# A change to a kernel

A Trainium2 kernel in raw Bass. Each change is traced through the code before it is run; then its result is given, and at the end why.

## The inputs

From the reference program:

~~~python
kernel_name = 'mk_pixart_seq_d1_seqx_r4_915f68'
~~~

The reference program's inputs, by name, type and shape:

~~~text
x: float32 [4, 512, 256]
cond_1024: float32 [4, 256]
ctx_768: float32 [4, 512, 192]
L0_xcond_ln1_w: float32 [256]
L0_xcond_ln1_b: float32 [256]
L0_xcond_g1_w: float32 [256, 256]
L0_xcond_g1_b: float32 [256]
L0_xcond_b1_w: float32 [256, 256]
L0_xcond_b1_b: float32 [256]
L0_xcond_ln2_w: float32 [256]
L0_xcond_ln2_b: float32 [256]
L0_xcond_g2_w: float32 [256, 256]
L0_xcond_g2_b: float32 [256]
L0_xcond_b2_w: float32 [256, 256]
L0_xcond_b2_b: float32 [256]
L0_xcond_sa_wq: float32 [256, 1024]
L0_xcond_sa_wkv: float32 [256, 2048]
L0_xcond_sa_wo: float32 [1024, 256]
L0_xcond_sa_bo: float32 [256]
L0_xcond_ca_lnc_w: float32 [192]
L0_xcond_ca_lnc_b: float32 [192]
L0_xcond_ca_wq: float32 [256, 1024]
L0_xcond_ca_wkv: float32 [192, 2048]
L0_xcond_ca_wo: float32 [1024, 256]
L0_xcond_ca_bo: float32 [256]
L0_xcond_ff_w1: float32 [256, 1024]
L0_xcond_ff_b1: float32 [1024]
L0_xcond_ff_w2: float32 [1024, 256]
L0_xcond_ff_b2: float32 [256]
~~~

## The kernel

This version passes the check below. Parts that the changes do not touch are left out, as marked.

~~~python
import concourse.bass as bass
from concourse import mybir
from contextlib import ExitStack
F32 = mybir.dt.float32
F32R = mybir.dt.float32r
ALU = mybir.AluOpType
ACT = mybir.ActivationFunctionType
AX = mybir.AxisListType
NB = 4
N = 512
TT = N // 128
D = 256
KT = D // 128
DC = 192
CK = DC // KT
DH = 64
H = 16
NP = H // 2
FF = 4 * D
FT = FF // 128
EPS = 1e-5
QKV = 3 * 128
WQKV = KT * QKV
WPACK = WQKV + D
PAIRS = 2 * NP * NB
QUADS = PAIRS // 2
JOBS = 2 * QUADS
SCALE = DH ** -0.5
LOADS = (5, 11)
def build(nc, x_d, ctx_d, pack_d, cond_d, ada_d, cols_d, ctxln_d, rows_d, w1_d, w2_d, rope_d, out_d):
    stack = ExitStack()
    with stack:
        attention_only = ExitStack()
        def sb(name, shape, dt=F32, where=stack):
            return where.enter_context(nc.sbuf_tensor(name, shape, dt))
        def sem(name):
            return stack.enter_context(nc.semaphore(name))
# ... lines 38 to 56 left out
        def asb(name, shape, dt=F32):
            return sb(name, shape, dt, attention_only)
# ... lines 59 to 74 left out
        ones = asb("ones", [128, DH])
        av = asb("av", [128, N])
        inv = asb("inv", [128, N])
        o_hi = asb("o_hi", [128, 2, N], F32R)
        o_lo = asb("o_lo", [128, 2, N], F32R)
        ctx_in = asb("ctx_in", [128, TT, DC])
        ctx_ln = asb("ctx_ln", [128, KT, 2, KT])
        attention_only.close()
# ... lines 83 to 95 left out
        def tmp_of(j):
            return probs[:, 2:4, :, :] if j == 1 else tmp
        def eo_of(j):
            return acc[:, 1, :, :] if j == 1 else eo
        ps = stack.enter_context(nc.psum_tensor("ps", [128, 8, N], F32))
        def is_pair(g):
            return 0 <= g < PAIRS
        def is_quad(u):
            return 0 <= u < QUADS
        def is_job(j):
            return 0 <= j < JOBS
        def is_wide(u):
            return QUADS // 2 <= u < QUADS - 1
        def v_ps(u, tt):
            if is_wide(u):
                return ps[:, ((6, 7), (2, 3))[tt % 2][tt // 2], 0:D]
            return ps[:, (3 if u == QUADS - 1 else 5) + tt // 2, tt % 2 * D:(tt % 2 + 1) * D]
        def v_half(u, part):
            if is_wide(u):
                return slice(part, TT, 2), (ps[:, 6:8, 0:D], ps[:, 2:4, 0:D])[part]
            bank = (3 if u == QUADS - 1 else 5) + part
            return slice(2 * part, 2 * part + 2), ps[:, bank, :].rearrange("p (t d) -> p t d", t=2)
        def sum_ps(g):
            return ps[:, {PAIRS - 1: 6, PAIRS - 4: 4}.get(g, 0), :]
        def av_ps(g):
            return ps[:, 5 if g == PAIRS - 3 else 1, :]
        ada_ps = (ps[:, 0, :], ps[:, 1, :])
        last_ps = (ps[:, 7, :], ps[:, 6, :])
        def is_rest(j):
            return j % 2 == 0 and j >= JOBS // 2
        def out_ps(u, r):
            if u == QUADS - 1:
                return last_ps[r]
            return ps[:, (3 if is_job(2 * u + 6) and is_rest(2 * u + 6) else 5, 6)[r], :]
        def job_ps(j, e):
            return ps[:, (0, 2)[e] if j == 2 else (4 if is_rest(j) or is_wide((j - 3) // 2) else 3) + e, :]
        def hid_ps(f):
            return ps[:, (f + 3) % 4, :]
        def ln_ps(n, r):
            return ps[:, (6 if n >= LAST - 1 else 2, 7)[r], :]
        def score_ps(i):
            return ps[:, 2 * (i % 2):2 * (i % 2) + 2, :]
        def peak_ps(i):
            return ps[:, 4 + 2 * (i % 2):6 + 2 * (i % 2), :]
# ... lines 140 to 160 left out
        ln_split = sem("ln_split")
        biased = sem("biased")
        w_loaded = sem("w_loaded")
        w_high = sem("w_high")
        w_split = sem("w_split")
        projected = sem("projected")
        roped = sem("roped")
# ... lines 168 to 173 left out
        maxed = sem("maxed")
        max_landed = sem("max_landed")
        v_projected = sem("v_projected")
        v_kept = [sem(f"v_kept{r}") for r in range(2)]
# ... lines 178 to 189 left out
        o_high = sem("o_high")
        o_low = sem("o_low")
        o_projected = sem("o_projected")
        o_added = sem("o_added")
# ... lines 194 to 205 left out
        X, C = 0, 1
# ... lines 207 to 210 left out
        LAST = len(order) - 1
        def norm_of(kind, sublayer, b):
            return NB + b if kind == C else (b, 2 * NB + b, 3 * NB + b)[sublayer]
# ... lines 214 to 221 left out
        stats_in = {at[0]: n for n, at in norm_at.items()}
# ... lines 223 to 226 left out
        bias_in.update({13: 0, 15: 1, 18: 2, 21: 3})
        bias_in.pop(PAIRS - 2)
        bias_in[PAIRS - 1] = norm_of(X, 2, 0)
        v_in = {2 * u - 1: u for u in range(QUADS - 1)}
        v_in[PAIRS - 4] = QUADS - 1
        STATS = 2 * TT + 1
        STEPS = 6
        ADA_STEPS = 4 * KT
        place = (1, 0, 2, 3)
        split_in = {8 * w + dp: (w + 1, m) for w in range(NP - 1) for m, dp in zip((1, 0, 2, 3), (3, 4, 6, 9))}
        def source(n):
            kind, b, _ = order[n]
            return (x[:, b, :, :], 128) if kind == X else (ctx_in[:, :, :], 128)
        def quad(u):
            w, b = divmod(u, NB)
            return w, b, w // (NP // 2)
        def loads_until(w):
            return 16 * sum(LOADS[i // (NP // 2)] for i in range(w + 1))
        def refine_rstd(eng, n):
            eng.wait_ge(ln_guess, 2 * n + 2)
            eng.tensor_tensor(newton[:, :], rstd[:, :], rstd[:, :], ALU.mult).then_inc(ln_newton, 1)
            eng.wait_ge(ln_newton, STEPS * n + 1)
            eng.tensor_tensor(newton[:, :], newton[:, :], var_eps[:, :], ALU.mult).then_inc(ln_newton, 1)
            eng.wait_ge(ln_newton, STEPS * n + 2)
            eng.tensor_scalar(newton[:, :], newton[:, :], -0.5, 1.5, ALU.mult, ALU.add).then_inc(ln_newton, 1)
            eng.wait_ge(ln_newton, STEPS * n + 3)
            eng.tensor_tensor(rstd[:, :], newton[:, :], rstd[:, :], ALU.mult).then_inc(ln_newton, 1)
            eng.wait_ge(ln_newton, STEPS * n + 4)
            eng.tensor_tensor(newton[:, :], mean_var[:, :, 0], rstd[:, :], ALU.mult).then_inc(ln_newton, 1)
            eng.wait_ge(ln_newton, STEPS * n + 5)
            eng.tensor_scalar(centre[:, :], newton[:, :], -1.0, None, ALU.mult).then_inc(ln_newton, 1)
        def norm_split(eng, n, r):
            kind, b, _ = order[n]
            rows = source(n)[1]
            high, low = (xn_hi, xn_lo) if kind == X else (ctx_hi, ctx_lo)
            eng.wait_ge(ln_scaled, 2 * n + r + 1)
            eng.tensor_tensor(low[0:rows, b, r, :], y[0:rows, r, :], high[0:rows, b, r, :], ALU.subtract)\
               .then_inc(ln_split, 1)
# ... lines 265 to 279 left out
        def _(sp):
            def load_weights(w):
                raw = w_raw.rearrange("p m (k a c) -> p m k a c", k=KT, a=2)
                for a in range(2):
                    pack = pack_d[2 * w + a]
                    if w < NP // 2:
                        for kt in range(KT):
                            sp.dma_start(raw[:, 0:3, kt, a, :],
                                         pack[:, kt * QKV:(kt + 1) * QKV].rearrange("p (m c) -> p m c", m=3))\
                              .then_inc(w_loaded, 16)
                    else:
                        sp.dma_start(raw[:, 0, :, a, :], pack[:, 0:KT * 128].rearrange("p (k c) -> p k c", k=KT))\
                          .then_inc(w_loaded, 16)
                        first, second = KT * 128, KT * 128 + 256
                        for rows, kt, src, at in ((slice(0, CK), 0, slice(0, CK), first),
                                                  (slice(CK, 128), 0, slice(0, 128 - CK), second),
                                                  (slice(0, 64), 1, slice(128 - CK, CK), second),
                                                  (slice(64, 128), 1, slice(128 - CK, CK), second)):
                            sp.dma_start(raw[rows, 1:3, kt, a, :],
                                         pack[src, at:at + 256].rearrange("p (m c) -> p m c", m=2))\
                              .then_inc(w_loaded, 16)
                sp.dma_start(w_raw[:, 3, :].rearrange("p (a c) -> p a c", a=2),
                             pack_d[2 * w:2 * w + 2, :, WQKV:WPACK].rearrange("a p c -> p a c"))\
                  .then_inc(w_loaded, 16)
            def load_ctx(b):
                sp.dma_start(ctx_in[:, :, :], ctx_d[b].rearrange("(t p) d -> p t d", p=128)).then_inc(ctx_loaded, 16)
            def load_ctx_ln():
                for rows, r, src in ((slice(0, CK), 0, slice(0, CK)), (slice(CK, 128), 0, slice(0, 128 - CK)),
                                     (slice(0, 64), 1, slice(128 - CK, CK)), (slice(64, 128), 1, slice(128 - CK, CK))):
                    sp.dma_start(ctx_ln[rows, r, :, :], ctxln_d[src]).then_inc(ctx_ln_in, 16)
            def land(j):
                u, k = j // 2, 1 - j % 2
                sp.wait_ge(rotated, 2 * j + 2)
                for a in range(2):
                    g = 2 * u + a
                    if g >= 4:
                        sp.wait_ge(scored, 4 * (g - 4) + 4)
                    sp.dma_start(raw_qk[:, g % 4, k, :], eo_of(j)[64 * a:64 * a + 64, :, :]).then_inc(landed[a], 16)
            def land_max(g):
                sp.wait_ge(maxed, 4 * g + 4)
                if g == 0:
                    sp.wait_ge(const_ready, 6)
                else:
                    sp.wait_ge(scored, 4 * (g - 1) + 4)
                for h in range(2):
                    sp.dma_start(max_rows[DH * h:DH * h + 1, :].bitcast(F32), neg_max[:, g % 2, h, :])\
                      .then_inc(max_landed, 16)
            def load_x(b):
                sp.dma_start(x[:, b, :, :], x_d[b].rearrange("(t p) d -> p t d", p=128)).then_inc(x_in[b], 16)
            load_x(0)
            load_weights(0)
            load_x(1)
            load_x(2)
            land(0)
            land(1)
# ... lines 335 to 339 left out
            for p in range(PAIRS):
# ... lines 341 to 345 left out
                    load_ctx_ln()
                if p % 8 == 1 and p // 8 < NP - 1:
                    w = p // 8
                    sp.wait_ge(w_split, 4 * w + 4)
                    load_weights(w + 1)
                n = rows_in_period.get(p)
                if n is not None and order[n][0] == C and order[n][1] + 1 < NB:
                    sp.wait_ge(ln_rows, TT * (n + 1))
                    load_ctx(order[n][1] + 1)
                if p == PAIRS - 6:
                    sp.wait_ge(w_split, 4 * NP)
                    sp.dma_start(w1_raw[:, :, :], w1_d).then_inc(ffw_loaded, 16)
                if p == PAIRS - 4:
                    sp.wait_ge(rotated, 2 * JOBS)
                    sp.dma_start(w2_raw[:, :, :], w2_d).then_inc(ffw2_loaded, 16)
            for b in range(NB):
                for r in range(2):
# ... lines 363 to 389 left out
            def rotate(j):
                pool.wait_ge(roped, 2 * j + 2)
                if j == 0:
                    pool.wait_ge(rope_turned, 1)
                else:
                    pool.wait_ge(landed[0], 16 * j)
                    pool.wait_ge(landed[1], 16 * j)
                pool.tensor_tensor(eo[:, 0, :], tmp[:, 0, 0, :], tmp[:, 1, 1, :], ALU.subtract).then_inc(rotated, 1)
                pool.tensor_tensor(eo[:, 1, :], tmp[:, 0, 1, :], tmp[:, 1, 0, :], ALU.add).then_inc(rotated, 1)
# ... lines 399 to 450 left out
        def _(act):
# ... lines 452 to 459 left out
            def guess_rstd(n):
                act.wait_ge(ln_step, STATS * (n + 1))
                act.activation(rstd[:, :], var_eps[:, :], ACT.Ln).then_inc(ln_guess, 1)
                act.wait_ge(ln_guess, 2 * n + 1)
                act.activation(rstd[:, :], rstd[:, :], ACT.Exp, scale=-0.5).then_inc(ln_guess, 1)
            def keep_ctx_ln():
                act.wait_ge(ctx_ln_in, 64)
                act.copy(ctx_ln[CK:128, 0, :, 0:1], ctx_ln[CK:128, 0, :, 1:2]).then_inc(ctx_ln_kept, 1)
            def norm_rows(n):
                src, rows = source(n)
                act.wait_ge(ln_newton, STEPS * (n + 1))
                if n > 0:
                    act.wait_ge(ln_split, 2 * n)
                for tt in range(TT):
                    if order[n][0] == C:
                        act.activation(z[:, tt, DC:D], src[:, tt, 128:DC], ACT.Identity, bias=centre[:, tt:tt + 1],
                                       scale=rstd[:, tt:tt + 1])
                    act.activation(z[:, tt, 0:src.shape[-1]], src[:, tt, :], ACT.Identity, bias=centre[:, tt:tt + 1],
                                   scale=rstd[:, tt:tt + 1]).then_inc(ln_rows, 1)
# ... lines 479 to 489 left out
                act.activation(y[0:rows, r, :], turned_rows, ACT.Identity, bias=shift, scale=scale)
                act.activation(high, turned_rows, ACT.Identity, bias=shift, scale=scale).then_inc(ln_scaled, 1)
            def split_weights(w, m):
                act.wait_ge(w_loaded, loads_until(w))
                if w > 0:
                    last = NB * w - 1
                    if m == 0:
                        act.wait_ge(projected, 4 * last + 4)
                    elif m == 1:
                        act.wait_ge(projected, 4 * last + 2)
                    elif m == 2:
                        act.wait_ge(v_projected, 2 * last + 2)
                    else:
                        act.wait_ge(o_projected, 2 * last + 2)
                if m < 2:
                    for kt in range(KT):
                        c = slice(kt * D, (kt + 1) * D)
                        copied = act.copy(w_hi[:, m, c].rearrange("p (e a f) -> p e a f", e=2, a=4),
                                          w_raw[:, m, c].rearrange("p (a e f) -> p e a f", e=2, a=4))
                    copied.then_inc(w_high, 1)
                else:
                    act.copy(w_hi[:, m, :], w_raw[:, m, :]).then_inc(w_high, 1)
            def exp(g, i):
                act.wait_ge(scored, 4 * g + i + 1)
                if g > 0:
                    act.wait_ge(averaged, 4 * (g - 1) + i + 1)
                    act.wait_ge(added, 3 * (g - 1) + max(i, 1))
                act.activation(probs[:, i, :, :], score_ps(i), ACT.Exp, scale=SCALE).then_inc(exped, 1)
            def guess_inverse(g):
                act.wait_ge(summed, g + 1)
                if g > 0:
                    act.wait_ge(inverted, g)
                act.activation(inv[:, :], sum_ps(g), ACT.Ln).then_inc(logged, 1)
                act.wait_ge(logged, g + 1)
                act.activation(inv[:, :], inv[:, :], ACT.Exp, scale=-1.0).then_inc(guessed, 1)
            def high_qk(g):
                act.wait_ge(landed[g % 2], 16 * (2 * (g // 2) + 2))
                if g >= 2:
                    act.wait_ge(scored, 4 * (g - 2) + 4)
                act.copy(hi[:, g % 2, :, :], raw_qk[:, g % 4, :, :]).then_inc(qk_high, 1)
            def keep_av(g):
                act.wait_ge(averaged, 4 * g + 4)
                if g > 0:
                    act.wait_ge(o_ready, g)
                act.copy(av[:, :], av_ps(g)).then_inc(av_kept, 1)
            def high_o(g):
                act.wait_ge(o_ready, g + 1)
                if g >= 2:
                    act.wait_ge(o_projected, 2 * (g // 2))
                act.copy(o_hi[:, g % 2, :], sum_ps(g)).then_inc(o_high, 1)
            def keep_v(u, part):
                act.wait_ge(v_projected, 2 * u + part + 1)
                if u >= 2:
                    act.wait_ge(averaged, 4 * (2 * u - 3) + 4)
                tokens, banks = v_half(u, part)
                act.copy(v[:, u % 2, tokens, :], banks).then_inc(v_kept[part], 1)
            def split_ffw(m, c):
                cut = slice(c * N, (c + 1) * N)
                if m == 0:
                    act.wait_ge(v_projected, 2 * QUADS)
                    act.wait_ge(ffw_loaded, 16)
                    high, raw = w1_hi.rearrange("p k f -> p (k f)"), w1_raw.rearrange("p k f -> p (k f)")
                else:
                    act.wait_ge(ffw2_loaded, 16)
                    high, raw = w2_hi.rearrange("p k f -> p (k f)"), w2_raw.rearrange("p k f -> p (k f)")
                act.copy(high[:, cut], raw[:, cut]).then_inc(ffw_high, 1)
            def period(p):
                u = p // 2
                if is_pair(p):
                    for i in range(TT):
                        exp(p, i)
                if is_pair(p + 2):
                    high_qk(p + 2)
                if is_pair(p - 1):
                    guess_inverse(p - 1)
                if p in rows_in_period:
                    norm_rows(rows_in_period[p])
                if p == 5:
                    keep_ctx_ln()
                if p in split_in:
                    split_weights(*split_in[p])
                if is_pair(p - 1):
                    high_o(p - 1)
# ... lines 573 to 619 left out
            def gelu(b, f):
                act.wait_ge(hid_mm, 8 * b + f + 1)
                act.activation(hid_ps(f), hid_ps(f), ACT.Gelu,
                               bias=cols[:, 8 * KT + f:8 * KT + f + 1]).then_inc(hid_ready, 1)
# ... lines 624 to 650 left out
        def _(pe):
# ... lines 652 to 660 left out
            def turn_rope():
                pe.wait_ge(const_ready, 6)
                pe.wait_ge(rope_wide, 2)
                for s in range(2):
                    for tt in range(TT):
                        mm = pe.transpose(ps[:, 5 + s, tt * 128:(tt + 1) * 128],
                                          eo[:, s, tt * 128:(tt + 1) * 128], ident[:, :])
                mm.then_inc(rope_turned, 1)
            def parts(out, a_hi, a_lo, b_hi, b_lo, first=True, last=True):
                pe.matmul(out, a_hi, b_hi, start=first, stop=False)
                pe.matmul(out, a_hi, b_lo, start=False, stop=False)
                return pe.matmul(out, a_lo, b_hi, start=False, stop=last)
            def norm(n, r):
# ... lines 674 to 680 left out
                elif n == 2:
                    pe.wait_ge(*((roped, 6), (maxed, 4))[r])
                out = ln_ps(n, r)
                for tt in range(TT):
                    mm = pe.transpose(out[0:rows, tt * 128:(tt + 1) * 128],
                                      z[:, tt, r * rows:(r + 1) * rows], ident[:, :])
                mm.then_inc(ln_turned, 1)
            def project(j):
                u, k = j // 2, 1 - j % 2
                w, b, phase = quad(u)
                whole = not is_rest(j)
                if whole:
                    pe.wait_ge(w_split, 4 * w + place[k] + 1)
                    pe.wait_ge(ln_split, 2 * norm_of(X, phase, b) + 2)
                a_hi, a_lo = (xn_hi, xn_lo) if whole else (ctx_hi, ctx_lo)
                for e in range(2):
                    if j == 1:
                        pe.wait_ge(roped, e + 1)
                    for kt in range(KT if whole else 1):
                        c = slice(kt * 256 + e * 128, kt * 256 + (e + 1) * 128)
                        mm = parts(job_ps(j, e), w_hi[:, k, c], w_lo[:, k, c], a_hi[:, b, kt, :], a_lo[:, b, kt, :],
                                   whole and kt == 0, not whole or kt == KT - 1)
                    mm.then_inc(projected, 1)
            halves = (slice(0, 64), slice(64, 128))
            def project_rest(j):
                w, b, _ = quad(j // 2)
                pe.wait_ge(maxed, 4 * (j - 3) + 3)
                pe.wait_ge(w_split, 4 * w + 1)
                pe.wait_ge(ln_split, 2 * norm_of(C, 1, b) + 2)
                for n, (w_, a_) in enumerate(((w_hi, ctx_hi), (w_hi, ctx_lo), (w_lo, ctx_hi))):
                    for e, half in enumerate(halves):
                        c = slice(256 + e * 128, 256 + (e + 1) * 128)
                        pe.matmul(job_ps(j, e), w_[half, 1, c], a_[half, b, 1, :], start=(n == 0), stop=False)
            def project_3(e, kt):
                if e == 0 and kt == 0:
                    pe.wait_ge(w_split, 2)
                    pe.wait_ge(ln_split, 4)
                if e == 1 and kt == 0:
                    pe.wait_ge(maxed, 3)
                c = slice(kt * 256 + e * 128, kt * 256 + (e + 1) * 128)
                mm = parts(job_ps(3, e), w_hi[:, 0, c], w_lo[:, 0, c], xn_hi[:, 1, kt, :], xn_lo[:, 1, kt, :],
                           kt == 0, kt == 1)
                if kt == 1:
                    mm.then_inc(projected, 1)
            def project_v(u):
                w, b, phase = quad(u)
                pe.wait_ge(w_split, 4 * w + 3)
                if u == 0:
                    pe.wait_ge(rope_kept, 1)
                a_hi, a_lo = (ctx_hi, ctx_lo) if phase == 1 else (xn_hi, xn_lo)
                for tt in (0, 2, 1, 3) if is_wide(u) else range(TT):
                    cut = slice(tt * 128, (tt + 1) * 128)
                    first = is_wide(u) or tt % 2 == 0
                    for kt in range(1 if phase == 1 else KT):
                        c = slice(kt * 256, (kt + 1) * 256)
                        for n, (a_, w_) in enumerate(((a_hi, w_hi), (a_hi, w_lo), (a_lo, w_hi))):
                            mm = pe.matmul(v_ps(u, tt), a_[:, b, kt, cut], w_[:, 2, c],
                                           start=first and kt == 0 and n == 0, stop=(phase == 0 and kt == KT - 1 and n == 2),
                                           skip_group_check=True)
                    if phase == 0 and tt % 2 == 1:
                        mm.then_inc(v_projected, 1)
            def project_v_rest(u):
                b = quad(u)[1]
                for t in range(2):
                    for n, (a_, w_) in enumerate(((ctx_hi, w_hi), (ctx_hi, w_lo), (ctx_lo, w_hi))):
                        for r, half in enumerate(halves):
                            cut = slice((2 * r + t) * 128, (2 * r + t + 1) * 128)
                            mm = pe.matmul(v_ps(u, 2 * r + t), a_[half, b, 1, cut], w_[half, 2, 256:512],
                                           start=False, stop=(n == 2), skip_group_check=True)
                            if n == 2 and (t == 1 if not is_wide(u) else r == 1):
                                mm.then_inc(v_projected, 1)
            def project_out(u, r):
                w = quad(u)[0]
                if r == 0:
                    pe.wait_ge(o_low, 2 * u + 2)
                    pe.wait_ge(w_split, 4 * w + 4)
                out = out_ps(u, r)
                for t in range(2):
                    cut = slice((2 * r + t) * 128, (2 * r + t + 1) * 128)
                    for a in range(2):
                        c = slice(a * D, (a + 1) * D)
                        mm = parts(out[:, t * D:(t + 1) * D], o_hi[:, a, cut], o_lo[:, a, cut],
                                   w_hi[:, 3, c], w_lo[:, 3, c], a == 0, a == 1)
                mm.then_inc(o_projected, 1)
            def left_in(p, banks):
                u = p // 2
                if p % 2 == 0 and is_quad(u - 1):
                    for r in range(2):
                        if (3 if is_job(p + 4) and is_rest(p + 4) else 5, 6)[r] in banks:
                            pe.wait_ge(o_added, 2 * (u - 1) + r + 1)
                if p in v_in:
                    held = ((6, 7), (2, 3)) if is_wide(v_in[p]) else ((3,), (4,)) if v_in[p] == QUADS - 1 else ((5,), (6,))
                    for part in range(2):
                        if any(bank in banks for bank in held[part]):
                            pe.wait_ge(v_kept[part], v_in[p] + 1)
            def score(g, kt):
                if g == 0 and kt == 0:
                    pe.wait_ge(ada_step, 2 * ADA_STEPS)
                    pe.wait_ge(roped, 6)
                if g == 0 and kt == 1:
                    pe.wait_ge(ln_scaled, 5)
                    pe.wait_ge(roped, 7)
                if kt == 0:
                    if g == 1:
                        pe.wait_ge(qk_low_1, 1)
                    else:
                        pe.wait_ge(qk_low, max(g, 1))
                    pe.wait_ge(max_landed, 32 * (g + 1))
                    if g > 0 and g != PAIRS - 2:
                        pe.wait_ge(av_kept, g)
                    if g > 1 and g != PAIRS - 2:
                        pe.wait_ge(o_low, g - 1)
                if kt == 1:
                    left_in(g - 1, (2, 3))
                if kt == 1 and g - 1 in turned_in:
                    pe.wait_ge(ln_scaled, 2 * turned_in[g - 1] + 1)
                if kt >= 2:
                    pe.wait_ge(exped, 4 * g + kt - 1)
                cut = slice(kt * 128, (kt + 1) * 128)
                out = score_ps(kt)
                half = (slice(0, DH), slice(DH, 128))
                q_hi, k_hi = hi[:, g % 2, 0, :], hi[:, g % 2, 1, :]
                q_lo, k_lo = lo[:, g % 4, 0, :], lo[:, g % 4, 1, :]
                for h in range(2):
                    pe.matmul(out[:, h, :], pick[half[h], :], max_rows[half[h], :], start=True, stop=False)
                for h in range(2):
                    pe.matmul(out[:, h, :], k_hi[half[h], cut], q_hi[half[h], :], start=False, stop=False)
                for h in range(2):
                    pe.matmul(out[:, h, :], k_hi[half[h], cut], q_lo[half[h], :], start=False, stop=False)
                for h in range(2):
                    mm = pe.matmul(out[:, h, :], k_lo[half[h], cut], q_hi[half[h], :], start=False, stop=True)
                mm.then_inc(scored, 1)
            def peak(g, i):
                p = g - 1
                if i == 0:
                    pe.wait_ge(qk_high, g + 1)
                    if p >= 0 and is_job(p + 3):
                        pe.wait_ge(roped, 2 * (p + 3) + 2)
                if g == 0 and i == 0:
                    pe.wait_ge(roped, 4)
                    pe.wait_ge(v_kept[0], 1)
                if g == 0 and i == 1:
                    pe.wait_ge(v_kept[1], 1)
                    pe.wait_ge(ln_scaled, 4)
                if i < 2:
                    left_in(p - 1, ((4, 5), (6, 7))[i])
                    if i == 0 and p == PAIRS - 2:
                        pe.wait_ge(o_low, PAIRS - 3)
                        pe.wait_ge(av_kept, PAIRS - 2)
                    if g == 1 and i == 1:
                        pe.wait_ge(ln_scaled, 6)
                    if i == 1 and p - 1 in turned_in:
                        pe.wait_ge(ln_scaled, 2 * turned_in[p - 1] + 2)
                else:
                    pe.wait_ge(maxed, 4 * g + i - 1)
                cut = slice(i, N, TT)
                out = peak_ps(i)
                for h in range(2):
                    half = slice(DH * h, DH * h + DH)
                    mm = pe.matmul(out[:, h, :], hi[half, g % 2, 0, cut], hi[half, g % 2, 1, :], start=True, stop=True)
                mm.then_inc(peaked, 1)
            def total(g):
                pe.wait_ge(added, 3 * g + (3 if g < PAIRS - 1 else 1))
                if g == PAIRS - 4:
                    pe.wait_ge(maxed, 4 * (g + 2) + 3)
                elif is_pair(g + 1):
                    pe.wait_ge(exped, 4 * (g + 1) + 3)
                else:
                    pe.wait_ge(o_added, 2 * (QUADS - 1))
                    pe.wait_ge(last_added, 1)
                for h in range(2):
                    out = sum_ps(g)[DH * h:DH * h + DH, :]
                    mm = pe.matmul(out, ones[:, :], acc[:, g % 2, h, :], start=True, stop=g < PAIRS - 1)
                    if g == PAIRS - 1:
                        mm = pe.matmul(out, ones[:, :], tmp[:, 0, h, :], start=False, stop=True)
                mm.then_inc(summed, 1)
            def average(g, kt):
# ... lines 858 to 864 left out
                for h in range(2):
                    c = a * 128 + h * DH
                    mm = pe.matmul(av_ps(g)[DH * h:DH * h + DH, :], v[:, u % 2, kt, c:c + DH], probs[:, kt, h, :],
                                   start=(kt == 0), stop=(kt == TT - 1))
                mm.then_inc(averaged, 1)
            def period(p):
                u = p // 2
                for i in range(TT):
                    if is_pair(p):
                        score(p, i)
                    if is_pair(p + 1):
                        peak(p + 1, i)
                if is_job(p + 4) and is_rest(p + 4):
                    project_rest(p + 4)
                if is_pair(p - 1):
                    total(p - 1)
                if is_pair(p):
                    for kt in range(TT):
                        average(p, kt)
                if is_pair(p + 1):
                    pe.wait_ge(maxed, 4 * (p + 1) + 4)
                if p in turned_in:
                    norm(turned_in[p], 0)
                    norm(turned_in[p], 1)
                if is_job(p + 4):
                    project(p + 4)
                if p in v_in:
                    project_v(v_in[p])
                if p % 2 == 0 and is_quad(u - 1):
                    project_out(u - 1, 0)
                    project_out(u - 1, 1)
                if p in v_in and quad(v_in[p])[2] == 1:
                    project_v_rest(v_in[p])
            def warm(count):
                pe.wait_ge(const_ready, 6)
                for _ in range(count):
                    pe.matmul(ps[:, 1, :], pick[:, :], max_rows[:, :], start=True, stop=True)
# ... lines 902 to 961 left out
                def blocks(first, last):
                    for f in range(first, last):
                        if f + 3 < FT:
                            hidden(f + 3)
                        down(f)
# ... lines 967 to 999 left out
        def _(dve):
            def gamma(a, kt, beta=0):
                at = ((2 * a + beta) * KT + kt) * NB
                return ada_ps[a][:, at:at + NB]
            def col(j, kt):
                return cols[:, j * KT + kt:j * KT + kt + 1]
# ... lines 1006 to 1023 left out
            def norm_stats(n):
                kind, b, _ = order[n]
                src = source(n)[0]
                if kind == C:
                    dve.wait_ge(ctx_loaded, 16 * (b + 1))
                elif n < NB:
                    dve.wait_ge(x_in[b], 16)
                else:
                    sublayer = (n - NB) // NB
                    dve.wait_ge(o_added, 2 * (NB * (NP // 2 * sublayer - 1) + b) + 2)
                for tt in range(TT):
                    dve.bn_stats(stats[:, tt, :], src[:, tt, :]).then_inc(ln_step, 1)
            def norm_means(n):
                dve.wait_ge(ln_step, STATS * n + TT)
                if n > 0:
                    dve.wait_ge(ln_rows, TT * n)
                for tt in range(TT):
                    dve.bn_aggr(mean_var[:, tt, :], stats[:, tt, :]).then_inc(ln_step, 1)
                dve.wait_ge(ln_step, STATS * n + 2 * TT)
                dve.tensor_scalar(var_eps[:, :], mean_var[:, :, 1], EPS, None, ALU.add).then_inc(ln_step, 1)
            def peak(g, i):
                dve.wait_ge(peaked, 4 * g + i + 1)
                if i == 0 and g > 1:
                    dve.wait_ge(max_landed, 32 * (g - 1))
                dve.tensor_reduce(neg_max[:, g % 2, :, i], peak_ps(i), AX.X, ALU.max, negate=True).then_inc(maxed, 1)
# ... lines 1049 to 1056 left out
                dve.tensor_tensor(o_ps, o_ps, av[:, :], ALU.mult).then_inc(o_ready, 1)
            def low_o(g):
                dve.wait_ge(o_high, g + 1)
                dve.tensor_tensor(o_lo[:, g % 2, :], sum_ps(g), o_hi[:, g % 2, :], ALU.subtract).then_inc(o_low, 1)
            def low_qk(g):
                dve.wait_ge(qk_high, g + 1)
                dve.tensor_tensor(lo[:, g % 4, :, :], raw_qk[:, g % 4, :, :], hi[:, g % 2, :, :], ALU.subtract)\
                   .then_inc(qk_low, 1)
            def rotate(j, e):
                dve.wait_ge(projected, 2 * j + e + 1)
                if j == 0:
                    dve.wait_ge(rope_kept, 1)
                elif j > 1 and e == 0:
                    dve.wait_ge(rotated, 2 * j)
                dve.tensor_tensor(tmp_of(j)[:, e, :, :], job_ps(j, e).unsqueeze(1).broadcast_to([128, 2, N]), rope[:, :, :],
                                  ALU.mult).then_inc(roped, 1)
            def turn(j):
                dve.wait_ge(roped, 2 * j + 2)
                dve.wait_ge(rotated, 2 * j)
                t = tmp_of(j)
                dve.tensor_tensor(eo_of(j)[:, 0, :], t[:, 0, 0, :], t[:, 1, 1, :], ALU.subtract).then_inc(rotated, 1)
                dve.tensor_tensor(eo_of(j)[:, 1, :], t[:, 0, 1, :], t[:, 1, 0, :], ALU.add).then_inc(rotated, 1)
            def add_out(u, r):
                _, b, phase = quad(u)
                if r == 0 and u >= 2 * NB:
                    dve.wait_ge(biased, NB * phase + b + 1)
                dve.wait_ge(o_projected, 2 * u + r + 1)
                rows = x[:, b, 2 * r:2 * r + 2, :]
                out = out_ps(u, r)
                dve.tensor_tensor(rows, out.rearrange("p (t d) -> p t d", d=D), rows, ALU.add)\
                   .then_inc(o_added, 1)
            def split_ffw(m):
                dve.wait_ge(ffw_high, 4 * m + 4)
                high, low, raw = ((w1_hi, w1_lo, w1_raw), (w2_hi, w2_lo, w2_raw))[m]
                dve.tensor_tensor(low[:, :, :], raw[:, :, :], high[:, :, :], ALU.subtract).then_inc(ffw_split, 1)
            def add_last_probs():
                dve.wait_ge(exped, 4 * PAIRS)
                dve.tensor_tensor(tmp[:, 0, :, :], probs[:, 2, :, :], probs[:, 3, :, :], ALU.add).then_inc(last_added, 1)
            def period(p):
                u = p // 2
                if is_pair(p + 1):
                    for i in range(TT):
                        peak(p + 1, i)
                if is_pair(p + 2):
                    low_qk(p + 2)
                if p == PAIRS - 3:
                    norm_stats(stats_in[p])
                if is_pair(p - 1):
# ... lines 1105 to 1112 left out
                    low_o(p - 1)
                if p == PAIRS - 2:
                    split_ffw(0)
                if is_job(p + 4):
                    rotate(p + 4, 0)
                    rotate(p + 4, 1)
                if p % 2 == 0 and is_quad(u - 1):
                    add_out(u - 1, 0)
                    add_out(u - 1, 1)
                if p == PAIRS - 2:
                    split_ffw(1)
            norm_stats(0)
# ... lines 1125 to 1151 left out
            def split_hid(b, f):
                dve.wait_ge(hid_ready, 8 * b + f + 1)
                if f >= 4:
                    dve.wait_ge(y_step, 8 * b + f - 3)
                dve.tensor_copy(hid_hi[:, f % 4, :], hid_ps(f)).then_inc(hid_rounded, 1)
                dve.wait_ge(hid_rounded, 8 * b + f + 1)
                dve.tensor_tensor(hid_lo[:, f % 4, :], hid_ps(f), hid_hi[:, f % 4, :], ALU.subtract)\
                   .then_inc(hid_split, 1)
# ... lines 1160 to 1195 left out
def kernel(**inputs):
# ... lines 1197 to 1199 left out
    def get(name):
        return np.asarray(inputs[name if name in inputs else "L0_xcond_" + name])
    def by_rows(a, tiles):
        return a.reshape(tiles, -1, a.shape[-1]).transpose(1, 0, 2)
    def pairs(a, apart):
        a = a.reshape(-1, NP, 2, DH // 2, 2) if apart else a.reshape(-1, NP, 2, 2, DH // 2)
        if apart:
            a = a.transpose(0, 1, 2, 4, 3)
        return a.reshape(-1, NP, 128).transpose(1, 0, 2)
    mid = H * DH
    pack = np.zeros((2 * NP, 128, WPACK), np.float32)
    for first, kind in ((0, "sa"), (NP, "ca")):
# ... lines 1212 to 1240 left out
    args = [nc.dram_tensor(n, a.shape, mybir.dt.from_np(a.dtype), kind="ExternalInput").ap()
            for n, a in arrays.items()]
    out = nc.dram_tensor("out", (NB, N, D), F32, kind="ExternalOutput").ap()
# ... lines 1244 to 1246 left out
~~~

## The check

Each version is built for the chip and then run in the instruction-level simulator with its race detector on. The run must end, and the outputs must be finite and agree with the reference within bounds. A version can fail by a data race, a semaphore race, a deadlock, NaN or inf, wrong values, a read of memory that it has not written, or a refusal by the build. The simulator fills memory that was never written with NaN and refuses most reads of bytes that still belong to an earlier tile.

## Change 1, to the kernel above

~~~diff
--- before.py
+++ after.py
@@ -27,6 +27,7 @@
 JOBS = 2 * QUADS
 SCALE = DH ** -0.5
 LOADS = (5, 11)
+SWAPPED = range(36, 56)
 def build(nc, x_d, ctx_d, pack_d, cond_d, ada_d, cols_d, ctxln_d, rows_d, w1_d, w2_d, rope_d, out_d):
     stack = ExitStack()
     with stack:
@@ -75,8 +76,8 @@
         ones = asb("ones", [128, DH])
         av = asb("av", [128, N])
         inv = asb("inv", [128, N])
-        o_hi = asb("o_hi", [128, 2, N], F32R)
-        o_lo = asb("o_lo", [128, 2, N], F32R)
+        o_hi = asb("o_hi", [128, 3, N], F32R)
+        o_lo = asb("o_lo", [128, 3, N], F32R)
         ctx_in = asb("ctx_in", [128, TT, DC])
         ctx_ln = asb("ctx_ln", [128, KT, 2, KT])
         attention_only.close()
@@ -106,13 +107,16 @@
             return 0 <= j < JOBS
         def is_wide(u):
             return QUADS // 2 <= u < QUADS - 1
+        def wide_banks(u, part):
+            return ((4, 2) if 2 * u - 2 in SWAPPED else (6, 2))[part]
         def v_ps(u, tt):
             if is_wide(u):
-                return ps[:, ((6, 7), (2, 3))[tt % 2][tt // 2], 0:D]
+                return ps[:, wide_banks(u, tt % 2) + tt // 2, 0:D]
             return ps[:, (3 if u == QUADS - 1 else 5) + tt // 2, tt % 2 * D:(tt % 2 + 1) * D]
         def v_half(u, part):
             if is_wide(u):
-                return slice(part, TT, 2), (ps[:, 6:8, 0:D], ps[:, 2:4, 0:D])[part]
+                bank = wide_banks(u, part)
+                return slice(part, TT, 2), ps[:, bank:bank + 2, 0:D]
             bank = (3 if u == QUADS - 1 else 5) + part
             return slice(2 * part, 2 * part + 2), ps[:, bank, :].rearrange("p (t d) -> p t d", t=2)
         def sum_ps(g):
@@ -124,11 +128,16 @@
         def is_rest(j):
             return j % 2 == 0 and j >= JOBS // 2
         def out_ps(u, r):
-            if u == QUADS - 1:
-                return last_ps[r]
-            return ps[:, (3 if is_job(2 * u + 6) and is_rest(2 * u + 6) else 5, 6)[r], :]
+            return last_ps[r] if u == QUADS - 1 else ps[:, 5 + r, :]
+        def job_bank(j, e):
+            if j == 2:
+                return (0, 2)[e]
+            p = j - 4
+            if p in SWAPPED and is_rest(j):
+                return 6 + e
+            return (4 if p >= QUADS - 1 and p % 2 == 1 and p not in SWAPPED else 3) + e
         def job_ps(j, e):
-            return ps[:, (0, 2)[e] if j == 2 else (4 if is_rest(j) or is_wide((j - 3) // 2) else 3) + e, :]
+            return ps[:, job_bank(j, e), :]
         def hid_ps(f):
             return ps[:, (f + 3) % 4, :]
         def ln_ps(n, r):
@@ -161,6 +170,7 @@
         ln_split = sem("ln_split")
         biased = sem("biased")
         w_loaded = sem("w_loaded")
+        wo_loaded = sem("wo_loaded")
         w_high = sem("w_high")
         w_split = sem("w_split")
         projected = sem("projected")
@@ -227,13 +237,22 @@
         bias_in.update({13: 0, 15: 1, 18: 2, 21: 3})
         bias_in.pop(PAIRS - 2)
         bias_in[PAIRS - 1] = norm_of(X, 2, 0)
-        v_in = {2 * u - 1: u for u in range(QUADS - 1)}
+        v_in = {2 * u - 1: u for u in range(QUADS - 1) if 2 * u - 1 not in SWAPPED and 2 * u - 2 not in SWAPPED}
+        v_in.update({2 * u - 2: u for u in range(QUADS) if 2 * u - 2 in SWAPPED})
         v_in[PAIRS - 4] = QUADS - 1
+        out_in = {2 * u + 2: u for u in range(QUADS - 1) if 2 * u + 2 not in SWAPPED}
+        out_in.update({2 * u + 3: u for u in range(QUADS) if 2 * u + 3 in SWAPPED})
         STATS = 2 * TT + 1
         STEPS = 6
         ADA_STEPS = 4 * KT
         place = (1, 0, 2, 3)
-        split_in = {8 * w + dp: (w + 1, m) for w in range(NP - 1) for m, dp in zip((1, 0, 2, 3), (3, 4, 6, 9))}
+        split_in = {}
+        for w in range(NP - 1):
+            swapped = 8 * w + 6 in SWAPPED
+            split_in[8 * w + 3] = (w + 1, 1)
+            split_in[8 * w + 4] = (w + 1, 0)
+            split_in[8 * w + (5 if swapped else 6)] = (w + 1, 2)
+            split_in[8 * w + (10 if swapped and 8 * w + 10 in SWAPPED else 9)] = (w + 1, 3)
         def source(n):
             kind, b, _ = order[n]
             return (x[:, b, :, :], 128) if kind == X else (ctx_in[:, :, :], 128)
@@ -241,7 +260,7 @@
             w, b = divmod(u, NB)
             return w, b, w // (NP // 2)
         def loads_until(w):
-            return 16 * sum(LOADS[i // (NP // 2)] for i in range(w + 1))
+            return 16 * sum(LOADS[i // (NP // 2)] - 1 for i in range(w + 1))
         def refine_rstd(eng, n):
             eng.wait_ge(ln_guess, 2 * n + 2)
             eng.tensor_tensor(newton[:, :], rstd[:, :], rstd[:, :], ALU.mult).then_inc(ln_newton, 1)
@@ -298,9 +317,10 @@
                             sp.dma_start(raw[rows, 1:3, kt, a, :],
                                          pack[src, at:at + 256].rearrange("p (m c) -> p m c", m=2))\
                               .then_inc(w_loaded, 16)
+            def load_out_weights(w):
                 sp.dma_start(w_raw[:, 3, :].rearrange("p (a c) -> p a c", a=2),
                              pack_d[2 * w:2 * w + 2, :, WQKV:WPACK].rearrange("a p c -> p a c"))\
-                  .then_inc(w_loaded, 16)
+                  .then_inc(wo_loaded, 16)
             def load_ctx(b):
                 sp.dma_start(ctx_in[:, :, :], ctx_d[b].rearrange("(t p) d -> p t d", p=128)).then_inc(ctx_loaded, 16)
             def load_ctx_ln():
@@ -328,6 +348,7 @@
                 sp.dma_start(x[:, b, :, :], x_d[b].rearrange("(t p) d -> p t d", p=128)).then_inc(x_in[b], 16)
             load_x(0)
             load_weights(0)
+            load_out_weights(0)
             load_x(1)
             load_x(2)
             land(0)
@@ -346,8 +367,12 @@
                     load_ctx_ln()
                 if p % 8 == 1 and p // 8 < NP - 1:
                     w = p // 8
+                    sp.wait_ge(w_split, 4 * w + 3)
+                    load_weights(w + 1)
+                if p % 8 == 3 and p // 8 < NP - 1:
+                    w = p // 8
                     sp.wait_ge(w_split, 4 * w + 4)
-                    load_weights(w + 1)
+                    load_out_weights(w + 1)
                 n = rows_in_period.get(p)
                 if n is not None and order[n][0] == C and order[n][1] + 1 < NB:
                     sp.wait_ge(ln_rows, TT * (n + 1))
@@ -490,7 +515,10 @@
                 act.activation(y[0:rows, r, :], turned_rows, ACT.Identity, bias=shift, scale=scale)
                 act.activation(high, turned_rows, ACT.Identity, bias=shift, scale=scale).then_inc(ln_scaled, 1)
             def split_weights(w, m):
-                act.wait_ge(w_loaded, loads_until(w))
+                if m < 3:
+                    act.wait_ge(w_loaded, loads_until(w))
+                else:
+                    act.wait_ge(wo_loaded, 16 * (w + 1))
                 if w > 0:
                     last = NB * w - 1
                     if m == 0:
@@ -534,9 +562,9 @@
                 act.copy(av[:, :], av_ps(g)).then_inc(av_kept, 1)
             def high_o(g):
                 act.wait_ge(o_ready, g + 1)
-                if g >= 2:
-                    act.wait_ge(o_projected, 2 * (g // 2))
-                act.copy(o_hi[:, g % 2, :], sum_ps(g)).then_inc(o_high, 1)
+                if g >= 3:
+                    act.wait_ge(o_projected, 2 * ((g - 3) // 2) + 2)
+                act.copy(o_hi[:, g % 3, :], sum_ps(g)).then_inc(o_high, 1)
             def keep_v(u, part):
                 act.wait_ge(v_projected, 2 * u + part + 1)
                 if u >= 2:
@@ -558,14 +586,14 @@
                 if is_pair(p):
                     for i in range(TT):
                         exp(p, i)
-                if is_pair(p + 2):
-                    high_qk(p + 2)
                 if is_pair(p - 1):
                     guess_inverse(p - 1)
                 if p in rows_in_period:
                     norm_rows(rows_in_period[p])
                 if p == 5:
                     keep_ctx_ln()
+                if is_pair(p + 2):
+                    high_qk(p + 2)
                 if p in split_in:
                     split_weights(*split_in[p])
                 if is_pair(p - 1):
@@ -689,9 +717,8 @@
                 u, k = j // 2, 1 - j % 2
                 w, b, phase = quad(u)
                 whole = not is_rest(j)
-                if whole:
-                    pe.wait_ge(w_split, 4 * w + place[k] + 1)
-                    pe.wait_ge(ln_split, 2 * norm_of(X, phase, b) + 2)
+                pe.wait_ge(w_split, 4 * w + place[k] + 1)
+                pe.wait_ge(ln_split, 2 * norm_of(X if whole else C, phase, b) + 2)
                 a_hi, a_lo = (xn_hi, xn_lo) if whole else (ctx_hi, ctx_lo)
                 for e in range(2):
                     if j == 1:
@@ -699,18 +726,18 @@
                     for kt in range(KT if whole else 1):
                         c = slice(kt * 256 + e * 128, kt * 256 + (e + 1) * 128)
                         mm = parts(job_ps(j, e), w_hi[:, k, c], w_lo[:, k, c], a_hi[:, b, kt, :], a_lo[:, b, kt, :],
-                                   whole and kt == 0, not whole or kt == KT - 1)
-                    mm.then_inc(projected, 1)
+                                   kt == 0, whole and kt == KT - 1)
+                    if whole:
+                        mm.then_inc(projected, 1)
             halves = (slice(0, 64), slice(64, 128))
             def project_rest(j):
-                w, b, _ = quad(j // 2)
-                pe.wait_ge(maxed, 4 * (j - 3) + 3)
-                pe.wait_ge(w_split, 4 * w + 1)
-                pe.wait_ge(ln_split, 2 * norm_of(C, 1, b) + 2)
+                b = quad(j // 2)[1]
                 for n, (w_, a_) in enumerate(((w_hi, ctx_hi), (w_hi, ctx_lo), (w_lo, ctx_hi))):
                     for e, half in enumerate(halves):
                         c = slice(256 + e * 128, 256 + (e + 1) * 128)
-                        pe.matmul(job_ps(j, e), w_[half, 1, c], a_[half, b, 1, :], start=(n == 0), stop=False)
+                        mm = pe.matmul(job_ps(j, e), w_[half, 1, c], a_[half, b, 1, :], start=False, stop=(n == 2))
+                        if n == 2:
+                            mm.then_inc(projected, 1)
             def project_3(e, kt):
                 if e == 0 and kt == 0:
                     pe.wait_ge(w_split, 2)
@@ -759,20 +786,24 @@
                     cut = slice((2 * r + t) * 128, (2 * r + t + 1) * 128)
                     for a in range(2):
                         c = slice(a * D, (a + 1) * D)
-                        mm = parts(out[:, t * D:(t + 1) * D], o_hi[:, a, cut], o_lo[:, a, cut],
+                        slot = (2 * u + a) % 3
+                        mm = parts(out[:, t * D:(t + 1) * D], o_hi[:, slot, cut], o_lo[:, slot, cut],
                                    w_hi[:, 3, c], w_lo[:, 3, c], a == 0, a == 1)
                 mm.then_inc(o_projected, 1)
-            def left_in(p, banks):
-                u = p // 2
-                if p % 2 == 0 and is_quad(u - 1):
+            def left_in(p, first):
+                if is_job(p + 4):
+                    for e in range(2):
+                        if job_bank(p + 4, e) in (first, first + 1):
+                            pe.wait_ge(roped, 2 * (p + 4) + e + 1)
+                if p in out_in:
                     for r in range(2):
-                        if (3 if is_job(p + 4) and is_rest(p + 4) else 5, 6)[r] in banks:
-                            pe.wait_ge(o_added, 2 * (u - 1) + r + 1)
+                        if 5 + r in (first, first + 1):
+                            pe.wait_ge(o_added, 2 * out_in[p] + r + 1)
                 if p in v_in:
-                    held = ((6, 7), (2, 3)) if is_wide(v_in[p]) else ((3,), (4,)) if v_in[p] == QUADS - 1 else ((5,), (6,))
+                    u = v_in[p]
                     for part in range(2):
-                        if any(bank in banks for bank in held[part]):
-                            pe.wait_ge(v_kept[part], v_in[p] + 1)
+                        if (wide_banks(u, part) == first if is_wide(u) else (3 if u == QUADS - 1 else 5) + part in (first, first + 1)):
+                            pe.wait_ge(v_kept[part], u + 1)
             def score(g, kt):
                 if g == 0 and kt == 0:
                     pe.wait_ge(ada_step, 2 * ADA_STEPS)
@@ -791,7 +822,7 @@
                     if g > 1 and g != PAIRS - 2:
                         pe.wait_ge(o_low, g - 1)
                 if kt == 1:
-                    left_in(g - 1, (2, 3))
+                    left_in(g - 1, 2)
                 if kt == 1 and g - 1 in turned_in:
                     pe.wait_ge(ln_scaled, 2 * turned_in[g - 1] + 1)
                 if kt >= 2:
@@ -814,8 +845,6 @@
                 p = g - 1
                 if i == 0:
                     pe.wait_ge(qk_high, g + 1)
-                    if p >= 0 and is_job(p + 3):
-                        pe.wait_ge(roped, 2 * (p + 3) + 2)
                 if g == 0 and i == 0:
                     pe.wait_ge(roped, 4)
                     pe.wait_ge(v_kept[0], 1)
@@ -823,7 +852,7 @@
                     pe.wait_ge(v_kept[1], 1)
                     pe.wait_ge(ln_scaled, 4)
                 if i < 2:
-                    left_in(p - 1, ((4, 5), (6, 7))[i])
+                    left_in(p - 1, (4, 6)[i])
                     if i == 0 and p == PAIRS - 2:
                         pe.wait_ge(o_low, PAIRS - 3)
                         pe.wait_ge(av_kept, PAIRS - 2)
@@ -874,8 +903,6 @@
                         score(p, i)
                     if is_pair(p + 1):
                         peak(p + 1, i)
-                if is_job(p + 4) and is_rest(p + 4):
-                    project_rest(p + 4)
                 if is_pair(p - 1):
                     total(p - 1)
                 if is_pair(p):
@@ -890,11 +917,13 @@
                     project(p + 4)
                 if p in v_in:
                     project_v(v_in[p])
-                if p % 2 == 0 and is_quad(u - 1):
-                    project_out(u - 1, 0)
-                    project_out(u - 1, 1)
+                if is_job(p + 4) and is_rest(p + 4):
+                    project_rest(p + 4)
                 if p in v_in and quad(v_in[p])[2] == 1:
                     project_v_rest(v_in[p])
+                if p in out_in:
+                    project_out(out_in[p], 0)
+                    project_out(out_in[p], 1)
             def warm(count):
                 pe.wait_ge(const_ready, 6)
                 for _ in range(count):
@@ -1057,7 +1086,7 @@
                 dve.tensor_tensor(o_ps, o_ps, av[:, :], ALU.mult).then_inc(o_ready, 1)
             def low_o(g):
                 dve.wait_ge(o_high, g + 1)
-                dve.tensor_tensor(o_lo[:, g % 2, :], sum_ps(g), o_hi[:, g % 2, :], ALU.subtract).then_inc(o_low, 1)
+                dve.tensor_tensor(o_lo[:, g % 3, :], sum_ps(g), o_hi[:, g % 3, :], ALU.subtract).then_inc(o_low, 1)
             def low_qk(g):
                 dve.wait_ge(qk_high, g + 1)
                 dve.tensor_tensor(lo[:, g % 4, :, :], raw_qk[:, g % 4, :, :], hi[:, g % 2, :, :], ALU.subtract)\
@@ -1097,8 +1126,6 @@
                 if is_pair(p + 1):
                     for i in range(TT):
                         peak(p + 1, i)
-                if is_pair(p + 2):
-                    low_qk(p + 2)
                 if p == PAIRS - 3:
                     norm_stats(stats_in[p])
                 if is_pair(p - 1):
@@ -1113,12 +1140,16 @@
                     low_o(p - 1)
                 if p == PAIRS - 2:
                     split_ffw(0)
+                if is_pair(p + 2) and p not in stats_in:
+                    low_qk(p + 2)
                 if is_job(p + 4):
                     rotate(p + 4, 0)
                     rotate(p + 4, 1)
-                if p % 2 == 0 and is_quad(u - 1):
-                    add_out(u - 1, 0)
-                    add_out(u - 1, 1)
+                if is_pair(p + 2) and p in stats_in:
+                    low_qk(p + 2)
+                if p in out_in:
+                    add_out(out_in[p], 0)
+                    add_out(out_in[p], 1)
                 if p == PAIRS - 2:
                     split_ffw(1)
             norm_stats(0)
~~~

### Trace

1. Hunks in order.
 - Constant `SWAPPED` = 36..55. `o_hi`/`o_lo` go from 2 to 3 slots (+2 KiB per partition each).
 - `wide_banks`, `out_ps` and `job_bank` give new PSUM banks. New semaphore `wo_loaded`.
 - `v_in`, `out_in` and `split_in` are rescheduled. `loads_until` drops one load per w.
 - The out-weights load is split off, at p%8==3.
 - `split_weights` waits and the `high_o` slots and wait change. ACT moves `high_qk` later.
 - `project`/`project_rest` swap their order and their start flags.
 - `left_in` takes the first bank of a pair and adds `roped` waits; the old `roped` wait in `peak` goes.
 - PE puts the out projections last. DVE moves `low_qk` and uses `out_in`.

2. Tables: PAIRS=64, QUADS=32, JOBS=64. `v_in` drops u=19..28 from odd periods and gives them 36,38,..,54; u=0..18, 29 and 30 stay at 2u-1, and u=31 is at 60. Each u occurs once. `out_in` drops u=17..26 from 36..54 and places them at 37..55; u=27..30 stay at 56..62. Each u up to 30 occurs once.

3. Does anything lose u=31? The old test `p % 2 == 0 and is_quad(u - 1)` would have covered u=31 at p=64, while `out_in` stops at u=30. Whether `period(64)` runs, or the tail calls `project_out(QUADS - 1, r)` and `add_out` itself, is in lines that are left out. Printed `last_ps`, `add_last_probs` and `total`'s special last wait show a hand-shaped tail, which fits a separate call. No fault can be rested on this; it remains the main uncertainty.

4. Banks within a period.
 - p=28: job 32 has banks 3,4; out(13) has 5,6.
 - p=35: v(18) has 6,7,2,3; job 39 is odd and not swapped, so 4,5.
 - p=36: v(19) has 4,5,2,3; job 40 has 6,7; no out.
 - p=37: job 41 has 3,4; out(17) has 5,6.
 - p=55: job 59 has 3,4; out(26) has 5,6. p=56: job 60 has 3,4; out(27) has 5,6.
 - p=57: v(29) has 6,7,2,3; job 61 has 4,5. p=60: v(31) has 3,4; out(29) has 5,6; no job.
 These are disjoint. Norm banks 2 and 7 belong to periods in left-out tables. Cross-attention norms need `o_added` of u=12..15 (periods 26..32), and final norms need u=28..31 (58 on), so the printed waits give no reason for one to fall in 36..55.

5. Do writers find these banks empty? Banks 4..7 held peaks of p+1; `pe.wait_ge(maxed, 4 * (p + 1) + 4)` precedes `project`. Banks 2,3 held score kt=3; `average` reads the probabilities made from it, though its own wait is left out. The removed `maxed` wait in `project_rest` asked for 4(p+1)+3, less than the 4(p+1)+4 now ahead of it.

6. Does the next period wait for the readers? `score(g,1)` calls `left_in(g - 1, 2)` and `peak(p+1,i)` calls `left_in(p - 1, (4, 6)[i])`.
 - After p=36: peak 0 waits `v_kept[0]` >= 20 (banks 4,5), score kt=1 waits `v_kept[1]` (2,3), and peak 1 waits `roped` 81 and 82 (6,7).
 - After p=37: score kt=1 waits `roped` 83 (bank 3). Peak 0 waits `roped` 84 and `o_added` 35 (4,5). Peak 1 waits `o_added` 36 (6).
 - At the start, `left_in(-1, 2)` waits `roped` 7 and `left_in(-1, 4)` waits 8, as the removed line did. Job 2, in banks 0 and 2, is covered by `score(0,0)`'s `roped` 6.
 Every bank has its wait.

7. Accumulation. For a rest job `project` has start at kt==0 and leaves the group open; `project_rest` follows with start=False on the same columns. Only `project_v` lies between, on other banks, so no first-matmul clear touches the partial sum; the Trainium skill's PSUM page limits the clear to one bank's written quadrants. The two K=64 halves are different row tiles and write different banks. `projected` rises twice per job, in e order, at n==2, matching `2 * j + e + 1`.

8. The ctx operand: `project` now waits `ln_split` for `norm_of(C, phase, b)` and `w_split` 4w+1, before `project_rest` reads the same tensors. v(19) reads ctx b=3, awaited already for job 38.

9. O slots. Pair g takes g%3; `project_out` reads (2u+a)%3. For u=17, slots 34%3=1 and 35%3=2. Pair 36 uses slot 0. Pair 37 reuses slot 1 and waits `o_projected` 2*(34//2)+2=36, which is u=17 finished. Pair 38 waits 36 too. Pair 37's `high_o` is in period 38, after PE period 37. The last, g=63, waits 62, u=30 finished in period 62. `low_o` follows `o_high`. Clean.

10. Weights.
 - Loads per w without the out pack: 2*2=4, then 2*(1+4)=10, which equals 5-1 and 11-1.
 - `load_weights(w+1)` overwrites `raw[:, 0:3]` after `w_split` 4w+3. The out part overwrites index 3 after 4w+4.
 - For w=4: m=2 of w=5 splits at 37, after v(19) at 36 and before v(20) at 38. m=3 splits at 42, after out(19) at 41 and before out(20) at 43.
 - For w=6: m=2 at 53, v(27) at 52, v(28) at 54; m=3 at 57, out(27) at 56, out(28) at 58.
 - SP at 8w+3 waits for a split at 8w+1 or 8w+2, so it waits for no later period.
 - `wo_loaded` has one DMA per w, the next issued only after the previous split. `low_weights` is left out.

11. Can the moved `high_qk` close a cycle? It now follows `guess_inverse(p-1)`, which needs PE `total(p-1)`. That needs peaks of p+1, hence `qk_high` p+2, made in ACT period p-1. `norm_rows` needs statistics; the `low_o` block and anything before it precede the new place of `low_qk` on DVE. In statistic periods `rotate(p+4)` precedes `low_qk`, and PE `project(p+4)` needs nothing of `low_qk(p+2)`. PE's next `score(p+1)` needs only `qk_low` p+1. No cycle shows.

12. `keep_v`'s call is in left-out ACT lines. Its printed wait, `averaged` for pair 2u-3, is satisfied before period 2u-2, so the earlier v is safe if the call follows `v_in`. The SBUF total cannot be formed; the growth is 4 KiB, in the attention-only region whose space later tensors reuse (lines 83-95 left out).

13. Weighing: no printed line shows a fault. The riskiest new access is job 40 in banks 6,7 at p=36, closed by `pe.wait_ge(roped, 2 * (p + 4) + e + 1)` before peak 1 of the next period. The residue is the unseen tail for u=31, which would hang if it relied on `period(64)`. The forecast is that the version passes.

Verdict before the run: it passes the check (chance of passing: 66 in 100).

### Result

The version passed the check. It also gave the right result on a Trainium2 chip.

## Why change 1 passed

A near version failed with a semaphore race:

~~~text
SemaphoreRace: Activation (I-2007) waits for semaphore $126 w_loaded >= 64, which can be met by SP (I-53) (incremented it to 16), SP (I-54) (incremented it to 32), SP (I-55) (incremented it to 48), SP (I-56) (incremented it to 64) and also by SP (I-54) (incremented it to 32), SP (I-55) (incremented it to 48), SP (I-56) (incremented it to 64), SP (I-57) (incremented it to 80): on hardware the wait may pass after either.
~~~

From that version to this one:

~~~diff
--- before.py
+++ after.py
@@ -171,4 +171,5 @@
         biased = sem("biased")
         w_loaded = sem("w_loaded")
+        wo_loaded = sem("wo_loaded")
         w_high = sem("w_high")
         w_split = sem("w_split")
@@ -259,6 +260,6 @@
             w, b = divmod(u, NB)
             return w, b, w // (NP // 2)
-        def loads_until(w, m):
-            return 16 * (sum(LOADS[i // (NP // 2)] for i in range(w + 1)) - (m < 3))
+        def loads_until(w):
+            return 16 * sum(LOADS[i // (NP // 2)] - 1 for i in range(w + 1))
         def refine_rstd(eng, n):
             eng.wait_ge(ln_guess, 2 * n + 2)
@@ -320,5 +321,5 @@
                 sp.dma_start(w_raw[:, 3, :].rearrange("p (a c) -> p a c", a=2),
                              pack_d[2 * w:2 * w + 2, :, WQKV:WPACK].rearrange("a p c -> p a c"))\
-                  .then_inc(w_loaded, 16)
+                  .then_inc(wo_loaded, 16)
             def load_ctx(b):
                 sp.dma_start(ctx_in[:, :, :], ctx_d[b].rearrange("(t p) d -> p t d", p=128)).then_inc(ctx_loaded, 16)
@@ -515,5 +516,8 @@
                 act.activation(high, turned_rows, ACT.Identity, bias=shift, scale=scale).then_inc(ln_scaled, 1)
             def split_weights(w, m):
-                act.wait_ge(w_loaded, loads_until(w, m))
+                if m < 3:
+                    act.wait_ge(w_loaded, loads_until(w))
+                else:
+                    act.wait_ge(wo_loaded, 16 * (w + 1))
                 if w > 0:
                     last = NB * w - 1
~~~

The place that broke in the near version is the out-weights load, now issued apart from the rest. `load_weights(0)` makes 2 × 2 = 4 DMAs, and `load_out_weights(0)` follows at once with a fifth, with no wait between.

In the near version all five incremented `w_loaded`, and `loads_until` gave 16 × (5 − 1) = 64 for m < 3. The message says that 64 can be met by I-53 to I-56 or by I-54 to I-57. I-57 is likely the out-weights DMA; counted in place of I-53, it lets ACT read a part of `w_raw` still in flight.

Here `.then_inc(wo_loaded, 16)` takes the fifth off. Only four DMAs can then make 64, because the next `load_weights` stands behind `sp.wait_ge(w_split, 4 * w + 3)`. `wo_loaded` has one DMA per w, and the next stands behind `4 * w + 4`.

The earlier kernel shared the semaphore safely: every split waited for all the loads up to its w (five, or 80, for w = 0), and the next loads waited for `4 * w + 4`.

The deciding rule is in the message, and the Trainium skill's DMA page agrees: DMAs in flight that share a semaphore can fill each other's count. The chip run reported for this version was right; no chip run of the near version is shown.

The trace in hindsight. The forecast was right. Step 10 decided the case, but only in part: it recounted 4 and 10 loads, gave the waits at `4w+3` and `4w+4`, and noted that `wo_loaded` has one DMA per w. It treated the `4w+3` wait as protection of `raw[:, 0:3]` and did not ask whether another DMA could meet the `w_loaded` count.

Steps 3, 5, 10 and 12 rested partly on left-out lines: the tail for u=31, the wait in `average`, `low_weights` and the call of `keep_v`. The pass settles the tail for u=31, and that the build found room for the third slot.

To carry over. When a load is split so that some waits need only its first DMAs, check whether a later DMA on the same semaphore is ordered neither after the wait nor after the DMAs that the wait counts; if so, the count does not say which DMAs have landed.
